# A change to a kernel

A Trainium2 kernel in raw Bass for eight cores. Each change is traced through the code before it is run; then its result is given, and at the end why.

## The inputs

The reference program's inputs, by name, type and shape, before any split over the cores:

~~~text
x: float32 [16, 128, 256]
ctx_512: float32 [16, 128, 64]
L0_xattn_Wc: float32 [256, 256]
L0_xattn_bc: float32 [256]
L0_ffn_gate_w: float32 [8, 256]
L0_ffn_w1: float32 [8, 256, 176]
L0_ffn_w3: float32 [8, 256, 176]
L0_ffn_w2: float32 [8, 176, 256]
L0_ffn_sw1: float32 [256, 352]
L0_ffn_sw3: float32 [256, 352]
L0_ffn_sw2: float32 [352, 256]
L1_ffn_router_w: float32 [256, 32]
L1_ffn_router_bias: float32 [32]
L1_ffn_w_gate: float32 [32, 256, 128]
L1_ffn_w_up: float32 [32, 256, 128]
L1_ffn_w_down: float32 [32, 128, 256]
L1_ffn_sw_gate: float32 [256, 256]
L1_ffn_sw_up: float32 [256, 256]
L1_ffn_sw_down: float32 [256, 256]
L2_xattn_Wq: float32 [256, 256]
L2_xattn_Wkv_expand: float32 [512, 64]
L2_xattn_Wout: float32 [256, 256]
L2_ffn_w_gate_up: float32 [2048, 256]
L2_ffn_w_proj: float32 [256, 1024]
L3_ffn_gate_w: float32 [8, 256]
L3_ffn_gate_bias: float32 [8]
L3_ffn_shared_gw: float32 [704, 256]
L3_ffn_shared_dw: float32 [256, 352]
L3_ffn_up_w: float32 [8, 352, 256]
L3_ffn_down_w: float32 [8, 256, 176]
~~~

## The kernel

This version passes the check below. Parts that the changes do not touch are left out, as marked.

~~~python
from collections import namedtuple
from contextlib import ExitStack
import numpy as np
import concourse.bass as bass
from concourse import mybir
from concourse.alu_op_type import AluOpType as ALU
F32 = mybir.dt.float32
F32R = mybir.dt.float32r
BF16 = mybir.dt.bfloat16
ACT = mybir.ActivationFunctionType
AX = mybir.AxisListType.X
CORES = 8
P = 128
NT = 2
T = NT * P
D = 256
KD = D // P
CD = 64
UNITS = 2 * NT
# ... lines 20 to 25 left out
STRIP = 32
class Attention:
    def __init__(self, name, index, d, ng, own_kv, src, to_x, stats, keys, step):
        self.name, self.index, self.d, self.ng, self.slot = name, index, d, ng, P // ng
# ... lines 30 to 35 left out
        self.unit, self.step = UNITS * index, step
ATT = {
    "A0": Attention("A0", 0, 16, 2, False, "x", False, 0, "A0", 0),
    "A1": Attention("A1", 1, 8, 4, False, "x", True, 2, "A1", 8),
    "A2": Attention("A2", 2, 16, 2, True, "q", False, None, "A2", 24),
    "A3": Attention("A3", 3, 8, 4, False, "x", True, 6, "A1", 32),
}
def order(ng):
    res = [("T", 0, 0), ("K", 3, 0), ("F", 0, 0), ("F", 0, 1), ("T", 1, 0), ("K", 1, 0)]
    res += [e for s in range(2, ng) for e in (("F", 0, s), ("K", 1, 0))] + [("F", 1, 0), ("R", 0, 0), ("K", 1, 0), ("F", 1, 1)]
    for n in range(UNITS):
        beside = [("F", 1, s) for s in range(2, ng)] + [("T", 2, 0)] if n == 0 else []
        beside += [("R", n + 1, 0)] if n + 1 < UNITS else []
        beside += [("F", n + 2, s) for s in range(ng)] + [("T", n + 3, 0)] if n + 2 < UNITS else []
        each = -(-len(beside) // ng)
        for s in range(ng):
            res += [("S", n, s)] + [e for e in beside[s * each:(s + 1) * each] if e[1] < UNITS]
# ... lines 53 to 56 left out
            if s == 1 and n:
                res.append(("O", n - 1, 0))
    return res + [("P", UNITS - 1, ng - 1), ("O", UNITS - 1, 0)]
# ... lines 60 to 65 left out
def with_quant(stages, chunks, start):
# ... lines 67 to 69 left out
    at = [start + round(j * (len(stages) - 1 - start) / n) for j in range(n)]
    res = []
    for i, e in enumerate(stages):
        res.append(e)
        for j in range(n):
            if at[j] == i:
# ... lines 76 to 78 left out
def with_second_product(stages):
    return [("T", 0, 0), ("W", 0, 0)] + stages[1:]
# ... lines 81 to 83 left out
N_TQ = (N_GU + 8 * D) // TQ_C
# ... lines 85 to 87 left out
TQ_F0, TQ_A1, TQ_F1 = 3, 0, 7
BEFORE_A2 = TQ_F0 + TQ_A1 + TQ_F1
ORDER = {"A0": with_others(order(2), [("H", i, 0) for i in range(SPLIT_IN_A0)] + [("L", 0, 0)], H_START, H_EVERY),
         "A1": with_others(with_quant(order(4), range(TQ_F0, TQ_F0 + TQ_A1), 4), [("H", i, 0) for i in F1_EARLY], 18, 12),
         "A2": with_quant(with_second_product(order(2)), range(BEFORE_A2, N_TQ), 0), "A3": with_others(order(4), [("H", i, 0) for i in F3_EARLY], 8, 12)}
TURNED = {a: [e[:2] for e in ORDER[a] if e[0] in ("T", "R", "O", "Qs")] for a in ORDER}
# ... lines 94 to 99 left out
NBQ = 8
W_UP, W_DOWN, W_C = KD * P, 2 * KD * P, 2 * KD * P + D
class Experts:
    def __init__(self, blocks, step, w, stats, route):
        self.n, self.step, self.w, self.stats, self.route = blocks, step, w, stats, route
F0 = Experts(NB8, 0, 0, 1, 0)
F1 = Experts(NB32, NB8, NB8, 3, 1)
F2 = Experts(NBQ, NB8 + NB32, None, 5, None)
F3 = Experts(NB8, NB8 + NB32 + NBQ, NB8 + NB32, 7, 2)
FFN = {"F0": F0, "F1": F1, "F2": F2, "F3": F3}
NW = 2 * NB8 + NB32
IDLE_START, IDLE_KEYS = 9, 3
# ... lines 112 to 118 stand in the diff
LAG = 2
AHEAD = RING - LAG - 1
HALF_E = 32
GRAIN = 16
TURN_AT = 4
EARLY = range(AHEAD, RING)
def blocks_of_step(n):
    between, after, downs = [], [], []
    spread, down = 2, 2
# ... lines 128 to 147 left out
def weighed(f):
    return f in (F0, F3)
LIN_N = {"gate0": 8, "router1": 32, "gate3": 8, "wc": 256, "wq": 256, "wkv": 512, "wout": 256}
LIN_K = {k: 1 if k == "wkv" else KD for k in LIN_N}
LIN_AT = {k: sum(LIN_N[j] * LIN_K[j] for j in list(LIN_N)[:i]) for i, k in enumerate(LIN_N)}
LW_C = sum(LIN_N[k] * LIN_K[k] for k in LIN_N)
ROUTER_C = LIN_AT["wc"]
TURNS = ["wc", "F0", "F1", "wq", "wout", "F2", "F3"]
TURN_LN = {"F0": 1, "F1": 3, "wq": 4, "F2": 5, "F3": 7}
PRODUCTS = ["wc", "F0", "F1", "wq", "wout", "F3"]
ROUTER = {"F0": "gate0", "F1": "router1", "F3": "gate3"}
FIRST_TILE_EARLY = ("F1", "F3")
# ... lines 160 to 163 left out
KEYS2_UNITS = range(KEYS2_AT + 4, KEYS2_AT + 4 + 3 * UNITS, 3)
SEMAPHORES = (
    "ld_x0 ld_x1 ld_c ld_b ld_lw st_out0 st_out1 const ident mask pad lwh lwl chain "
    "bn ag ve rs ep "
    "ln_xn ln_t ln_hi ln_lo ln_mm ln_out wcb "
    "re wgt wts wtt wtk sel sw "
    "kx kt k2 vu kv_t kv_hi kv_mm kv_out ku_hi ku ku_t k2own "
    "axn qh qhi qlo tq q1 f mx rq q2 st ex pv ot tb rd on o qpad "
    "w0 w1 w2 w3 d0 d1 d2 d3 d4 d5 d6 d7 whi wlo gate gu sil mul wb ah al dn y ones sq sg ss ms rms acc half xhalf "
# ... lines 173 to 179 stand in the diff
        eng.wait_ge(semaphore, value)
def build(nc, x, ctx, lw, bias_c, bias_r, bias_g, wb, qw, out):
    stack = ExitStack()
    with stack:
        def sb(name, shape, dt=F32, where=stack):
            return where.enter_context(nc.sbuf_tensor(name, shape, dt))
        X = sb("X", [P, NT, D])
        CTX = sb("CTX", [P, NT, CD])
        XN = sb("XN", [P, NT, D])
        AO = sb("AO", [P, NT, D])
        XT = sb("XT", [P, 2, KD, T], F32R)
        LW = sb("LW", [P, LW_C])
        RW = sb("RW", [P, 2, ROUTER_C], F32R)
        XW = sb("XW", [P, KD, T])
        CT = sb("CT", [CD, T])
# ... lines 195 to 197 left out
        WD = sb("WD", [P, RING, D])
        IDENT = sb("IDENT", [P, P])
# ... lines 200 to 206 left out
        BC = sb("BC", [P, D])
# ... lines 208 to 215 left out
        WTS = sb("WTS", [P, NT, P], F32R)
        WT = sb("WT", [P, T], F32R)
# ... lines 218 to 226 left out
        QX = sb("QX", [P, UNITS, BANK], F32R)
        KS1 = {"A1": sb("KS1_A1", [P, UNITS, 4 * P], F32R)}
        VU = {"A1": sb("VU_A1", [P, UNITS, 4, STRIP])}
        WQ = sb("WQ", [P, N_GU + NBQ * D], F32R)
        KU = sb("KU", [P, 2, BANK], F32R)
        KK = sb("KK", [P, NT, D])
        KX = KU[:, 0]
        with ExitStack() as first_keys:
            KS1["A0"] = sb("KS1_A0", [P, UNITS, 2 * P], F32R, first_keys)
            VU["A0"] = sb("VU_A0", [P, UNITS, 2, STRIP], F32, first_keys)
        KS2 = sb("KS2", [P, UNITS, 4, 2, P], F32R)
        VU["A2"] = sb("VU_A2", [P, UNITS, 8, STRIP])
# ... lines 239 to 243 left out
        SIL = sb("SIL", [P, 3, T])
        AV = sb("AV", [P, HELD, T])
        AH = sb("AH", [P, 3, T], F32R)
        AL = sb("AL", [P, 3, T], F32R)
        sb("UNUSED", [P, 10 * BANK - (9 + HELD) * T])
        QA = sb("QA", [P, 2, TQ_C])
        QU, QG, QS, QD, QM = (sb(f"Q{n}", [P, 2, TQ_C], BF16) for n in "UGSDM")
        SQ = sb("SQ", [P, 2, T])
        SQ_SUM = sb("SQ_SUM", [P, T])
        B = [stack.enter_context(nc.psum_tensor(f"B{i}", [P, BANK], F32)) for i in range(8)]
        S = Semaphores(*(stack.enter_context(nc.semaphore(n)) for n in SEMAPHORES))
        WSEM = (S.w0, S.w1, S.w2, S.w3)
        DSEM = (S.d0, S.d1, S.d2, S.d3, S.d4, S.d5, S.d6, S.d7)
        def step_of(idx):
            return idx if idx < F3.w else idx + NBQ
        def turn_at(name):
            return NT * TURNS.index(name)
        def turn_bank(name, t):
            return B[(6 if name in FFN else 0) + t]
        def low_at(name):
            return NT * [n for n in TURNS if n in FFN].index(name)
        def xn_at(name):
            return NT * list(TURN_LN).index(name)
        def mm_at(name):
            return sum(1 if p in FFN else NT for p in PRODUCTS[:PRODUCTS.index(name)])
        def out_at(name):
            return sum(NT for p in PRODUCTS[:PRODUCTS.index(name)] if p not in FFN)
        def routed_at(f, i):
            return max(0, i - 2) + (NB8 - 2 if f is F3 else 0)
        def low_done(idx):
            return S.wlo, idx + 1
        def tokens(t):
            return bass.ts(t, P)
# ... lines 277 to 279 left out
            return view.rearrange("p (g j d) -> p j g d", g=a.ng, j=4)
        def turned_before(a, k):
            stage, n = TURNED[a.name][k - 2]
            return {"T": S.q1, "R": S.q2, "O": S.o, "Qs": S.q_s}[stage], (0 if stage == "Qs" else a.unit) + n + 1
        def quant_stages(f, i):
            if f not in QUANT_AT:
                return []
            steps, first = QUANT_AT[f]
            return [(stage, first + steps.index(i - late)) for stage, late in QUANT_STEPS if i - late in steps]
        def router_bank(name):
# ... lines 290 to 295 stand in the diff
        @block.sync
        def _(sp):
            sp.dma_start(X[:, 0], x[0]).then_inc(S.ld_x0, 16)
            sp.dma_start(CTX[:], ctx.rearrange("b p d -> p b d")).then_inc(S.ld_c, 16)
            sp.dma_start(X[:, 1], x[1]).then_inc(S.ld_x1, 16)
            def weights(idx):
                if idx >= RAW:
                    sp.wait_ge(*low_done(idx - RAW))
                sp.dma_start(WS[:, idx % RAW], wb[idx][:, 0:W_DOWN]).then_inc(WSEM[idx % RAW], 16)
# ... lines 305 to 308 left out
            def quant_load(c):
                ge(sp, S.q_g, c - 1)
                sp.dma_start(QA[:, c % 2], qw[:, bass.ts(c, TQ_C)]).then_inc((S.ld_q0, S.ld_q1)[c % 2], 16)
            for idx in range(RAW):
                weights(idx)
            sp.dma_start(LW[:], lw).then_inc(S.ld_lw, 16)
# ... lines 315 to 317 left out
            for idx in range(RAW, NW):
# ... lines 319 to 326 left out
                for c in range(2, N_TQ):
                    before = c - 2
                    if before < TQ_F0:
                        after = QUANT_AT[F0][0][before] + 3 + AHEAD + RAW
                    elif before < TQ_F0 + TQ_A1:
                        after = F0.n - 1 + AHEAD + RAW
                    elif before < BEFORE_A2:
                        after = F1.w + QUANT_AT[F1][0][before - TQ_F0 - TQ_A1] + 3 + AHEAD + RAW
                    else:
                        after = F1.w + F1.n - 1 + AHEAD + RAW
# ... lines 337 to 346 left out
        def _(pool):
# ... lines 348 to 352 left out
            def identity():
                const(nc.gpsimd.memset(IDENT[:], 0.0))
                nc.gpsimd.affine_select(out=IDENT[:], in_=IDENT[:], compare_op=ALU.not_equal, fill=1.0, base=0,
                                        pattern=[[-1, P]], channel_multiplier=1).then_inc(S.ident, 1)
                const(nc.gpsimd.memset(HALF[:], -0.5))
            def causal_mask(n):
                held, of_query, of_key = ((KK, 1, -1), (AO, -1, 1))[n]
# ... lines 360 to 367 left out
            def zero_keys(name):
                nc.gpsimd.memset(KS1[name][:].bitcast(F32), 0.0).then_inc(S.pad, 1)
                const(nc.gpsimd.memset(VU[name][:], 0.0))
            def values(name):
                a = ATT[name]
                pool.wait_ge(S.ld_c, 16)
                of_ctx = CTX[:].rearrange("p b (u g d) -> p (b u) g d", u=2, g=a.ng)
                nc.gpsimd.memset(VU[name][:, :, :, a.d:a.d + 1], 1.0)
                nc.gpsimd.tensor_copy(VU[name][:, :, :, 0:a.d], of_ctx).then_inc(S.vu, 1)
            def own_values_zero():
                a = ATT["A2"]
                const(nc.gpsimd.memset(VU["A2"][:], 0.0))
                nc.gpsimd.memset(VU["A2"][:, :, :, a.d:a.d + 1], 1.0).then_inc(S.vu, 1)
            def own_keys_zero(n):
                done = nc.gpsimd.memset(KS2[:, n].bitcast(F32), 0.0)
                if n == UNITS - 1:
                    done.then_inc(S.pad, 1)
            def housekeeping(i):
                if i == HOUSE_AT:
                    pool.wait_ge(S.o, UNITS)
# ... lines 388 to 393 left out
                if 0 <= i - HOUSE_AT - 3 < UNITS:
                    own_keys_zero(i - HOUSE_AT - 3)
            def own_keys(n):
                a, b, u, k = ATT["A2"], n // 2, n % 2, n % 2
                src, dst = heads(KK[:, b, bass.ts(u, P)], a), slots(KU[:, k], a)
                if n == 0:
                    pool.wait_ge(S.kt, 2)
                    pool.wait_ge(S.kv_mm, NT)
                    nc.gpsimd.memset(KU[:].bitcast(F32), -1.0).then_inc(S.pad, 1)
                    pool.wait_ge(S.pad, 4)
                pool.wait_ge(S.kv_out, b + 1)
# ... lines 405 to 410 left out
            def query_pads(a):
                ge(pool, S.rq, a.unit)
                for n in range(UNITS):
                    last = nc.gpsimd.memset(slots(QX[:, n], a)[:, :, :, a.rows:].bitcast(F32), 0.0)
                last.then_inc(S.qpad, 1)
            def split_low(idx):
                pool.wait_ge(S.whi, idx + 1)
                for half in range(2):
                    cols = bass.ts(half, W_UP)
# ... lines 420 to 422 left out
            def routers_low():
                pool.wait_ge(S.lwh, 1)
                nc.gpsimd.tensor_tensor(RW[:, 1], LW[:, 0:ROUTER_C], RW[:, 0].bitcast(F32), ALU.subtract).then_inc(S.lwl, 1)
# ... lines 426 to 448 left out
            def beside_attention(a):
                for stage, n, _ in ORDER[a]:
# ... lines 451 to 455 left out
                    if (a, stage, n) == ("A1", "O", 1):
                        root(3, 0)
            def group_ones():
                nc.gpsimd.memset(GROUP[:], 0.0).then_inc(S.group, 1)
                for g in range(P // TQ_G):
                    pool.wait_ge(S.group, g + 1)
                    nc.gpsimd.memset(GROUP[bass.ts(g, TQ_G), bass.ts(g, TQ_G)], 1.0).then_inc(S.group, 1)
                pool.wait_ge(S.group, 1 + P // TQ_G)
            def experts(f):
                for i in range(f.n):
# ... lines 466 to 468 left out
                    if f is F0:
                        housekeeping(i)
                    if f is F1:
                        if i in KEYS2_UNITS:
                            own_keys(KEYS2_UNITS.index(i))
            identity()
            query_pads(ATT["A0"])
# ... lines 476 to 483 left out
            pool.wait_ge(S.qh, UNITS)
            for t in range(NT):
                nc.gpsimd.tensor_tensor(X[:, t], X[:, t], BC[:], ALU.add).then_inc(S.wcb, 1)
            zero_keys("A1")
            values("A1")
# ... lines 489 to 491 left out
            pool.wait_ge(S.ln_xn, xn_at("F0") + NT)
# ... lines 493 to 498 left out
            experts(F0)
            query_pads(ATT["A1"])
            for t in range(NT):
                root(2, t)
            beside_attention("A1")
            root(3, 1)
            experts(F1)
            query_pads(ATT["A2"])
            for t in range(NT):
                root(4, t)
            beside_attention("A2")
# ... lines 510 to 514 left out
            query_pads(ATT["A3"])
# ... lines 516 to 521 left out
            experts(F3)
        @block.scalar
        def _(act):
            def split_high(idx):
# ... lines 526 to 528 left out
                nc.scalar.copy(WH[:, idx % RING], WS[:, idx % RAW]).then_inc(S.whi, 1)
            def routers_high():
                act.wait_ge(S.ld_lw, 16)
                nc.scalar.copy(RW[:, 0], LW[:, 0:ROUTER_C]).then_inc(S.lwh, 1)
            def keys(name, bank):
                a = ATT[name]
                act.wait_ge(S.kt, key_index(name) + 1)
                act.wait_ge(S.pad, key_index(name) + 1)
                for g in range(a.ng):
                    row = slice(g * a.slot, g * a.slot + a.rows + 1)
                    last = nc.scalar.copy(KS1[name][row, :, bass.ts(g, P)],
                                          bank[row].rearrange("p (n k) -> p n k", n=UNITS))
# ... lines 541 to 547 left out
            def rounded_mask(n):
                act.wait_ge(S.mask, 2)
                nc.scalar.copy((MQ, MK)[n][:], (KK, AO)[n][:].rearrange("p t d -> p (t d)")).then_inc(S.mask, 1)
            def high(name, *tiles):
                for t in tiles or range(NT):
                    act.wait_ge(S.ln_t, turn_at(name) + t + 1)
                    nc.scalar.copy(XT[:, 0, :, tokens(t)] if name in FFN else XW[:, :, tokens(t)], turn_bank(name, t)[:, 0:D].rearrange("p (c q) -> p c q", c=KD)).then_inc(S.ln_hi, 1)
            def query_high(a, xbase, n):
                b, u = n // 2, n % 2
                if n == 0:
                    act.wait_ge(S.qpad, a.index + 1)
                if a.src == "x":
                    act.wait_ge(S.axn, xbase + n + 1)
                    src = XN[:, b, bass.ts(u, P)]
                else:
                    act.wait_ge(S.ln_out, out_at("wq") + b + 1)
                    src = AO[:, b, bass.ts(u, P)]
                nc.scalar.copy(slots(QX[:, n], a)[:, :, :, 2 * a.d:3 * a.d], heads(src, a)).then_inc(S.qhi, 1)
# ... lines 566 to 575 left out
            def attention(a, xbase=None):
                query_high(a, xbase, 0)
                if a.index == 0:
                    keys("A0", B[0])
                for stage, n, s in ORDER[a.name]:
                    u0, q0 = a.unit + n, a.step + n * a.ng
                    if stage == "T":
                        act.wait_ge(S.tq, u0 + 1)
                        if n >= 2:
                            act.wait_ge(S.f, q0 - a.ng)
                        nc.scalar.copy(QXT1[:, n % 2], B[4 + TURNED[a.name].index(("T", n)) % 2][:]).then_inc(S.q1, 1)
                        if n + 1 < UNITS:
                            query_high(a, xbase, n + 1)
                    if stage == "R":
                        act.wait_ge(S.rq, u0 + 1)
# ... lines 591 to 596 stand in the diff
                        nc.scalar.activation(EX[:, (q0 + s) % 4], B[2 + s % 2][:], ACT.Exp, scale=a.scale).then_inc(S.ex, 1)
                    if stage == "P" and s == a.ng - 1:
                        act.wait_ge(S.pv, q0 + a.ng)
                        if n >= 2:
                            act.wait_ge(S.tb, u0 - 1)
                        nc.scalar.copy(OT[:, n % 2, 0:a.ng * P], B[6 + n % 2][:, 0:a.ng * P]).then_inc(S.ot, 1)
                    quant(stage, n)
                    if stage == "H":
                        split_high(n)
                    if stage == "L":
                        routers_high()
            def exponentials(f):
                if f is F0:
                    act.wait_ge(S.re, 1)
                    nc.scalar.activation(R8[1][:], R8[0][:], ACT.Exp).then_inc(S.ep, 1)
                else:
                    act.wait_ge(S.ln_mm, mm_at("F1" if f is F1 else "F3") + 1)
# ... lines 614 to 631 stand in the diff
                    act.wait_ge(S.pad, 3)
                    a = ATT["A2"]
                    for g in range(a.ng):
                        row = slice(g * a.slot, (g + 1) * a.slot)
                        last = nc.scalar.copy(KS2[row, n, :, g], B[7][row].rearrange("p (j k) -> p j k", j=4))
                    last.then_inc(S.k2own, 1)
            def experts(f):
                def silu(i):
                    n = f.step + i
                    act.wait_ge(S.gate, n + 1)
                    ge(act, S.mul, n - 2)
                    nc.scalar.activation(SIL[:, n % 3], B[n % 2][:, 0:T], ACT.Silu).then_inc(S.sil, 1)
                def hidden_high(i):
# ... lines 645 to 649 left out
                    nc.scalar.copy(AH[:, n % 3], AV[:, n % HELD]).then_inc(S.ah, 1)
                def token_weights():
                    turned = 1 if f is F0 else 2
                    act.wait_ge(S.wtt, turned)
                    nc.scalar.copy(WT[:], B[4][:, 0:T]).then_inc(S.wtk, 1)
                for i in range(f.n):
                    silu(i)
                    if f is F0 and SPLIT_IN_WC + i < RING:
                        split_high(SPLIT_IN_WC + i)
                    if f is F2:
# ... lines 660 to 667 left out
                    if f is F0 and i == KEYS1_AT:
                        keys("A1", B[5])
                    if f is F0 and i in MASKS_AT:
                        rounded_mask(MASKS_AT.index(i))
                    for stage, c in quant_stages(f, i):
                        quant(stage, c)
                    if f is F1:
                        own_keys(i - KEYS2_AT)
                if f is F2:
                    hidden_high(f.n - 1)
            act.wait_ge(S.ident, 1)
            nc.scalar.copy(IDENTR[:], IDENT[:]).then_inc(S.ident, 1)
            attention(ATT["A0"], 0)
            high("wc")
            for idx in range(SPLIT_IN_A0, SPLIT_IN_WC):
                split_high(idx)
            high("F0")
            exponentials(F0)
# ... lines 686 to 692 stand in the diff
            first_exp(1)
            high("wq", 1)
            attention(ATT["A2"])
            first_silu()
            high("wout")
            high("F2")
            experts(F2)
            first_exp(2)
            attention(ATT["A3"], 2 * UNITS)
            high("F3")
            exponentials(F3)
            experts(F3)
        @block.vector
        def _(dve):
# ... lines 707 to 722 left out
            def keys(name):
                a, j = ATT[name], key_index(name)
                kx = KX.rearrange("p (c s) -> p c s", s=a.slot)
                of_ctx = CTX[:].rearrange("p b (c d) -> p (b c) d", d=a.d)
# ... lines 727 to 733 left out
            def turn(name):
                if name in TURN_LN and name not in FIRST_TILE_EARLY:
                    for t in range(NT):
                        normalise(TURN_LN[name], t, slice(0, D), S.ln_xn)
                for t in range(NT):
                    if name in FIRST_TILE_EARLY and t:
                        normalise(TURN_LN[name], t, slice(0, D), S.ln_xn)
                    low_part(name, t)
            def query_source(t):
                dve.wait_ge(S.ln_mm, mm_at("wq") + t + 1)
                nc.vector.tensor_copy(AO[:, t], B[2 + t][:, 0:D]).then_inc(S.ln_out, 1)
            def low_part(name, t):
                dve.wait_ge(S.ln_hi, turn_at(name) + t + 1)
                hi = XT[:, 0, :, tokens(t)]
                nc.vector.tensor_tensor(XT[:, 1, :, tokens(t)], turn_bank(name, t)[:, 0:D].rearrange("p (c q) -> p c q", c=KD),
                                        hi.bitcast(F32), ALU.subtract).then_inc(S.ln_lo, 1)
            def product(name, stats_of=None):
                for t in range(NT):
                    dve.wait_ge(S.ln_mm, mm_at(name) + t + 1)
                    got = B[2 + t][:, 0:D]
                    if name == "wc":
# ... lines 755 to 778 left out
            def route_of_8(f, part):
                r0, r1, r5 = R8[0][:], R8[1][:], R8[5][:]
                soft = f is F0
                if part == 0 and soft:
                    dve.wait_ge(S.ln_mm, mm_at("F0") + 1)
# ... lines 784 to 803 left out
            def weights_in_two(v, at, n):
                high, low = WTS[:, :, at:at + n], WTS[:, :, HALF_E + at:HALF_E + at + n]
                link(nc.vector.tensor_copy(high, v))
                nc.vector.tensor_tensor(low, v, high.bitcast(F32), ALU.subtract).then_inc(S.wgt, 1)
# ... lines 808 to 837 left out
            def queries(a, n):
                b, cols = n // 2, bass.ts(n % 2, P)
# ... lines 840 to 845 left out
                else:
                    src = heads(AO[:, b, cols], a)
                    dve.wait_ge(S.ln_out, out_at("wq") + b + 1)
                    nc.vector.tensor_copy(qx[:, :, :, 0:a.d], src).then_inc(S.qh, 1)
                dve.wait_ge(S.qh, a.unit + n + 1)
                nc.vector.tensor_tensor(qx[:, :, :, a.d:2 * a.d], src, qx[:, :, :, 0:a.d].bitcast(F32),
                                        ALU.subtract).then_inc(S.qlo, 1)
            def quant(stage, c, bank=None, by_dve=False):
# ... lines 854 to 871 left out
                if stage == "Qo":
                    dve.wait_ge(S.q_k, c + 1)
                    dve.wait_ge(S.q_g, c + 1)
                    nc.vector.tensor_tensor(WQ[:, bass.ts(c, TQ_C)], QM[:, k], QG[:, k], ALU.mult).then_inc(S.q_out, 1)
            def attention(a, to_stats=None, before=None):
                if not a.own_kv:
                    dve.wait_ge(S.qpad, a.index + 1)
# ... lines 879 to 882 left out
                on = a.index // 2 * UNITS
                for stage, n, s in ORDER[a.name]:
                    u0, q0 = a.unit + n, a.step + n * a.ng
# ... lines 886 to 894 left out
                    if stage == "O":
                        b, cols = n // 2, bass.ts(n % 2, P)
                        if a.to_x and n == 2:
                            dve.wait_ge(S.qhi, a.unit + 2)
                            normalise(to_stats, 0, slice(0, D), S.ln_xn)
                        dve.wait_ge(S.tb, u0 + 1)
                        bank = B[4 + TURNED[a.name].index(("O", n)) % 2]
# ... lines 902 to 916 left out
                    if stage == "Qs":
                        quant("Qs", n, B[4 + TURNED[a.name].index(("Qs", n)) % 2])
# ... lines 919 to 921 left out
            def experts(f, to_stats=None):
                def mul(i):
# ... lines 924 to 927 left out
                    nc.vector.tensor_tensor(AV[:, n % HELD], B[2 + n % 2][:, 0:T], SIL[:, n % 3], ALU.mult).then_inc(S.mul, 1)
                def weigh(i):
# ... lines 930 to 932 left out
                    nc.vector.tensor_tensor(AV[:, n % HELD], B[4][:, 0:T], AV[:, n % HELD], ALU.mult).then_inc(S.sw, 1)
# ... lines 934 to 942 left out
                def add(i):
# ... lines 944 to 948 left out
                    for t in range(NT):
                        got = B[4 + n % 2][:, bass.ts(t, D)]
# ... lines 951 to 956 left out
                def route(part):
                    if f is F1:
                        route_of_32(f, part)
                    elif f is not F2:
                        route_of_8(f, part)
                route(0)
                if f is not F2:
                    route(1)
                for i in range(f.n):
# ... lines 966 to 975 left out
                    if f is F2 and i >= 1:
                        low(i - 1)
                    if f is F2 and i >= 2:
                        gather(i - 1)
                    if f is F1:
# ... lines 981 to 984 left out
                    if f is F0 and i == KEYS1_AT - 1:
                        keys("A1")
                    for stage, c in quant_stages(f, i):
                        if stage in ("Qs", "Qd", "Qr", "Qo"):
                            quant(stage, c, B[5 if f is F0 else 6], True)
                if f is F2:
                    low(f.n - 1)
                if f is F1:
                    add(f.n - LAG - 1)
                    dve.wait_ge(S.y, f.n - LAG)
                    for t in range(NT):
                        for i in range(f.n - LAG, f.n):
                            dve.wait_ge(S.dn, f.step + i + 1)
                            last = nc.vector.scalar_tensor_tensor(out=X[:, t], in0=down_bank(i)[:, bass.ts(t, D)],
# ... lines 999 to 1002 left out
                        if t:
                            normalise(to_stats, 0, slice(0, D), S.ln_xn)
# ... lines 1005 to 1007 left out
                if f is F2:
# ... lines 1009 to 1013 left out
            def finish(f, t, to_stats):
                at = NT * (F0, F2, F3).index(f) + t
                if t:
                    dve.wait_ge(S.dn, f.step + f.n)
                else:
                    dve.wait_ge(S.half, at // NT + 1)
                if f is F2:
                    dve.wait_ge(S.rms, t + 1)
                    done = nc.vector.scalar_tensor_tensor(out=X[:, t], in0=B[6 + t][:, 0:D], scalar=RI[:, t:t + 1],
                                                          in1=X[:, t], op0=ALU.mult, op1=ALU.add)
                else:
                    done = nc.vector.tensor_tensor(X[:, t], B[6 + t][:, 0:D], X[:, t], ALU.add)
                done.then_inc(S.acc, 1)
                if to_stats:
                    dve.wait_ge(S.acc, at + 1)
# ... lines 1029 to 1036 left out
            attention(ATT["A0"])
            product("wc", 1)
            turn("F0")
            experts(F0, 2)
            attention(ATT["A1"], 3, F0)
            turn("F1")
            experts(F1, 4)
            normalise(TURN_LN["wq"], 1, slice(0, D), S.ln_xn)
            query_source(0)
            dve.wait_ge(S.qpad, ATT["A2"].index + 1)
            queries(ATT["A2"], 0)
            queries(ATT["A2"], 1)
            query_source(1)
            attention(ATT["A2"])
            product("wout", 5)
            turn("F2")
            experts(F2, 6)
            attention(ATT["A3"], 7, F2)
            turn("F3")
            experts(F3)
# ... lines 1057 to 1062 stand in the diff
            def keys(name, bank):
                j = key_index(name)
                pe.wait_ge(S.kx, j + 1)
                for n in range(UNITS):
                    last = nc.tensor.transpose(bank[:, tokens(n)], KX[:, tokens(n)].bitcast(F32), IDENT[:])
                last.then_inc(S.kt, 1)
            def turn(name, *tiles):
                for t in tiles or range(NT):
                    if name not in FIRST_TILE_EARLY and t == (name in ("wc", "wout")):
                        keep_clock(IDLE_TURN[name], B[1] if name in FFN or name == "wq" else B[3], IDENTR[:], KS1["A0" if name in ("wc", "F0") else "A1"][:, 0])
                    if name in TURN_LN:
                        pe.wait_ge(S.ln_xn, xn_at(name) + t + 1)
                        src = XN
                    else:
                        a = ATT["A0" if name == "wc" else "A2"]
                        pe.wait_ge(S.o, a.unit + 2 * t + 2)
                        src = AO
                    for c in range(KD):
# ... lines 1081 to 1086 stand in the diff
                        keep_clock(2, B[1], IDENTR[:], KS1["A0" if name == "F0" else "A1"][:, 0])
            def router(name, *tiles):
                n, at = LIN_N[ROUTER[name]], LIN_AT[ROUTER[name]]
                pe.wait_ge(S.lwl, 1)
                for t in tiles:
                    res = router_bank(name)[:, bass.ts(t, n)]
                    for part in range(2):
                        pe.wait_ge((S.ln_hi, S.ln_lo)[part], (turn_at, low_at)[part](name) + t + 1)
                        for c in range(KD):
                            x, w = XT[:, part, c, tokens(t)], bass.ds(at + c * n, n)
# ... lines 1097 to 1102 left out
            def product(name, *tiles):
                pe.wait_ge(S.ld_lw, 16)
                n = LIN_N[name]
                for t in tiles or range(NT):
                    pe.wait_ge(S.ln_hi, turn_at(name) + t + 1)
                    res = B[2 + t][:, 0:n]
                    for c in range(KD):
                        w = bass.ds(LIN_AT[name] + c * n, n)
                        last = nc.tensor.matmul(res, XW[:, c, tokens(t)], LW[:, w], start=c == 0, stop=c == KD - 1)
# ... lines 1112 to 1116 left out
            def attention(a):
                def turned(stage, n):
                    k = TURNED[a.name].index((stage, n))
# ... lines 1120 to 1122 left out
                def queries(stage, n, signal):
                    bank = turned(stage, n)
                    for j in range(4):
                        last = nc.tensor.transpose(bank[:, tokens(j)], QX[:, n, tokens(j)].bitcast(F32), IDENT[:])
                    last.then_inc(signal, 1)
                def for_maxima(n, s):
                    pe.wait_ge(S.q1, a.unit + n + 1)
# ... lines 1130 to 1133 left out
                    for i in range(jn):
                        j = s * jn + i
                        keys = KS2[:, n, j].rearrange("p g k -> p (g k)") if a.own_kv else KS1[a.keys][:, n]
                        last = nc.tensor.matmul(B[s % 2][:, bass.ts(i, w)], QXT1[:, n % 2, tokens(j)], keys,
                                                start=not a.own_kv, stop=True, skip_group_check=a.own_kv)
                    last.then_inc(S.f, 1)
                def scores(n, s):
                    q0 = a.step + n * a.ng
                    ge(pe, S.ex, q0 + s - 1)
                    if not a.own_kv:
                        last = nc.tensor.matmul(B[2 + s % 2][:], KS1[a.keys][:, n, tokens(s)], QXT2[:, n % 2], start=True, stop=True)
                    else:
                        nc.tensor.matmul(B[2 + s % 2][:], IDENTR[:], MK[:], start=True, stop=False, skip_group_check=True)
                        for j in range(4):
                            last = nc.tensor.matmul(B[2 + s % 2][:, tokens(j)], KS2[:, n, j, s], QXT2[:, n % 2, tokens(j)],
                                                    start=False, stop=True, skip_group_check=True)
                    last.then_inc(S.st, 1)
# ... lines 1151 to 1156 stand in the diff
                        values_of = VU[a.keys][:, n, 4 * s + j if a.own_kv else s]
                        last = nc.tensor.matmul(B[6 + n % 2][bass.ts(j, STRIP), tokens(s)], values_of, EX[:, (q0 + s) % 4, tokens(j)],
                                                start=True, stop=True, skip_group_check=True)
                    last.then_inc(S.pv, 1)
                pe.wait_ge(S.k2, a.keys == "A1" and 2 or 1)
                pe.wait_ge(S.vu, {"A0": 1, "A1": 2, "A2": 3}[a.keys])
                for stage, n, s in ORDER[a.name]:
                    if stage == "T":
                        pe.wait_ge(S.qlo, a.unit + n + 1)
                        pe.wait_ge(S.qhi, a.unit + n + 1)
                        queries("T", n, S.tq)
# ... lines 1168 to 1172 left out
                    elif stage == "S":
                        pe.wait_ge(S.q2, a.unit + n + 1)
# ... lines 1175 to 1181 left out
                    elif stage == "W":
                        product("wq", 1)
                    elif stage == "K":
                        keep_clock(n, B[6 if a.own_kv else 3], IDENTR[:], KS1["A1" if a.index else "A0"][:, 0])
                    elif stage == "O":
                        bank = turned("O", n)
                        if n == UNITS - 1:
                            keep_clock(IDLE_LAST, B[1], IDENTR[:], KS1["A1" if a.index else "A0"][:, 0])
                        pe.wait_ge(S.ot, a.unit + n + 1)
                        for g in range(a.ng):
# ... lines 1192 to 1206 stand in the diff
                    pe.wait_ge(S.kv_out, NT)
                    ge(pe, S.k2own, n)
                    for j in range(4):
                        last = nc.tensor.transpose(B[7][:, tokens(j)], KU[:, n % 2, tokens(j)].bitcast(F32), IDENT[:])
                    last.then_inc(S.ku_t, 1)
            def experts(name):
                f = FFN[name]
                def gate_up(i):
                    n = f.step + i
                    if f is F2:
                        pe.wait_ge(S.q_out, N_TQ)
                    else:
                        pe.wait_ge(*low_done(f.w + i))
                        k = (f.w + i) % RING
                    ge(pe, S.sil, n - 1)
                    if i == 0 and f is not F2:
                        router(name, *range(name in FIRST_TILE_EARLY, NT))
                    for bank, side, signal in ((B[n % 2], 0, S.gate), (B[2 + n % 2], 1, S.gu)):
                        if side == 1:
                            if weighed(f):
# ... lines 1227 to 1232 stand in the diff
                            if i == 0 and side == 0:
                                pe.wait_ge((S.ln_hi, S.ln_lo)[part], (turn_at, low_at)[part](name) + NT)
                            for c in range(KD):
                                x, first, final = XT[:, part, c], part == 0 and c == 0, part == 1 and c == KD - 1
                                if f is F2:
                                    w = WQ[:, bass.ts((2 * c + side) * NBQ + i, P)]
                                    last = nc.tensor.matmul(bank[:, 0:T], w, x, start=first, stop=final)
                                    continue
                                at = bass.ds(side * W_UP + c * P, P)
                                last = nc.tensor.matmul(bank[:, 0:T], WH[:, k, at], x, start=first, stop=final)
                                if part == 0:
                                    nc.tensor.matmul(bank[:, 0:T], WL[:, k, at], x, start=False, stop=False)
                        last.then_inc(signal, 1)
                def weights_turned():
                    pe.wait_ge(S.wgt, f.route + 1)
                    for t in range(NT):
                        last = nc.tensor.transpose(B[4][:, tokens(t)], WTS[:, t].bitcast(F32), IDENT[:])
                    last.then_inc(S.wtt, 1)
                def weights_to_units(i):
                    if i == 2:
                        pe.wait_ge(S.wtk, 1 if f is F0 else 2)
                        pe.wait_ge(S.sel, 1)
                    ge(pe, S.sw, routed_at(f, i))
                    nc.tensor.matmul(B[4][:, 0:T], SEL8[:, bass.ts(i, P)], WT[:], start=True, stop=True).then_inc(S.wb, 1)
                def down(i):
                    n = f.step + i
                    if f is F2:
                        pe.wait_ge(S.al, i + 1)
                        w = WQ[:, bass.ds(N_GU + i * D, D)]
                        for t in range(NT):
                            res = B[6 + t][:, 0:D]
                            nc.tensor.matmul(res, AH[:, n % 3, tokens(t)], w, start=i == 0, stop=False)
                            last = nc.tensor.matmul(res, AL[:, n % 3, tokens(t)], w, start=False, stop=i == f.n - 1)
                        last.then_inc(S.dn, 1)
                        return
                    if f is not F1 and i >= 2:
# ... lines 1269 to 1273 left out
                    if f is F1:
                        ge(pe, S.y, i - 1)
                    for t in range(NT):
                        hidden = AV[:, n % HELD, tokens(t)]
                        if f is F1:
                            last = nc.tensor.matmul(B[4 + n % 2][:, bass.ts(t, D)], hidden, WD[:, idx % RING], start=True, stop=True)
                        else:
                            last = nc.tensor.matmul(B[6 + t][:, 0:D], hidden, WD[:, idx % RING], start=i == 0, stop=i == f.n - 1)
                    last.then_inc(S.dn, 1)
                def squares():
                    pe.wait_ge(S.sg, f.n - 2)
                    for t in range(NT):
                        nc.tensor.matmul(B[4 + t][:, 0:2], SQ_SUM[:, tokens(t)], ONES[:], start=True, stop=False)
                    pe.wait_ge(S.sq, f.n)
                    for t in range(NT):
                        last = nc.tensor.matmul(B[4 + t][:, 0:2], SQ[:, (f.n - 1) % 2, tokens(t)], ONES[:], start=False, stop=True)
                    last.then_inc(S.ss, 1)
                def last_downs():
                    for t in range(NT):
                        for i in range(f.n - 1 - LAG, f.n):
                            n = f.step + i
                            if f is F2:
# ... lines 1296 to 1299 left out
                                w, res = WQ[:, bass.ds(N_GU + i * D, D)], B[6 + t][:, 0:D]
                                nc.tensor.matmul(res, AH[:, n % 3, tokens(t)], w, start=False, stop=False)
                                last = nc.tensor.matmul(res, AL[:, n % 3, tokens(t)], w, start=False, stop=i == f.n - 1)
                            else:
# ... lines 1304 to 1307 left out
                                last = nc.tensor.matmul(B[6 + t][:, 0:D], AV[:, n % HELD, tokens(t)], WD[:, idx % RING],
# ... lines 1309 to 1313 left out
                if f is F2:
                    keep_clock(2, B[1], IDENTR[:], KS1["A1"][:, 0])
                behind = LAG + 1 if f is F2 else LAG
                for i in range(f.n + behind):
# ... lines 1318 to 1322 left out
                    if weighed(f) and i >= f.n - 1 or f is F2 and i >= f.n:
                        if i == (f.n - 1 if weighed(f) else f.n):
                            last_downs()
                    elif f is not F2:
# ... lines 1327 to 1332 left out
                    if f is F0 and i == KEYS1_AT:
                        ge(pe, S.q_s, sum(1 for j in QUANT_AT[F0][0] if j + 1 < KEYS1_AT))
                        keys("A1", B[5])
                    for stage, c in quant_stages(f, i):
                        if stage == "Qs":
                            if f is F0 and i >= KEYS1_AT:
                                pe.wait_ge(S.k2, 2)
                            elif f is F0:
                                pe.wait_ge(S.re, 1)
                            else:
                                pe.wait_ge(S.kv_out, NT)
                            ge(pe, S.q_s, c)
                            quant(c, B[5 if f is F0 else 6])
                    if f is F1:
                        own_keys(i - KEYS2_AT)
            pe.wait_ge(S.ones, 1)
            of_ones = XT[:, 0].rearrange("p c t -> p (c t)")
# ... lines 1350 to 1355 stand in the diff
            product("wc")
            turn("F0")
            experts("F0")
            keep_clock(IDLE_ATT["A1"], B[1], IDENTR[:], KS1["A1"][:, 0])
            attention(ATT["A1"])
            turn("F1")
            experts("F1")
            turn("wq", 0)
            keep_clock(IDLE_WQ, B[6], IDENTR[:], KS1["A1"][:, 0])
            product("wq", 0)
            turn("wq", 1)
            keep_clock(IDLE_WQ, B[6], IDENTR[:], KS1["A1"][:, 0])
            pe.wait_ge(S.mask, 4)
            attention(ATT["A2"])
            turn("wout")
            product("wout")
            turn("F2")
            experts("F2")
            keep_clock(IDLE_ATT["A3"], B[1], IDENTR[:], KS1["A1"][:, 0])
            attention(ATT["A3"])
            turn("F3")
            experts("F3")
def _tiles(w):
    return w.reshape(-1, P, w.shape[1]).transpose(1, 0, 2)
def _blocks(gate, up, down):
    n = -(-gate.shape[1] // P)
    res = np.zeros((n, P, W_C), np.float32)
    def padded(w):
        full = np.zeros((n * P, D), np.float32)
        full[:w.shape[0]] = w
        return full
    for at, w in ((0, gate), (W_UP, up)):
        sides = padded(w.T).reshape(n, P, KD, P)
        res[:, :, at:at + KD * P] = sides.transpose(0, 3, 2, 1).reshape(n, P, KD * P)
    res[:, :, W_DOWN:] = padded(down).reshape(n, P, D)
    return res
def _wide(w):
    return w.transpose(1, 0, 2).reshape(D, -1)
def layout(i):
    lin = {"gate0": i["L0_ffn_gate_w"].T, "wc": i["L0_xattn_Wc"].T, "router1": i["L1_ffn_router_w"],
           "wq": i["L2_xattn_Wq"].T, "wkv": i["L2_xattn_Wkv_expand"].T, "wout": i["L2_xattn_Wout"].T,
           "gate3": i["L3_ffn_gate_w"].T}
    lw = np.zeros((P, LW_C), np.float32)
    for k, w in lin.items():
        c, n = LIN_AT[k], LIN_N[k] * LIN_K[k]
        if k == "wkv":
            lw[0:CD, c:c + n] = w
# ... lines 1403 to 1405 left out
    w0 = _blocks(cat([i["L0_ffn_sw1"], _wide(i["L0_ffn_w1"])], 1), cat([i["L0_ffn_sw3"], _wide(i["L0_ffn_w3"])], 1),
                 cat([i["L0_ffn_sw2"], i["L0_ffn_w2"].reshape(-1, D)]))
    w1 = _blocks(cat([i["L1_ffn_sw_gate"], _wide(i["L1_ffn_w_gate"])], 1), cat([i["L1_ffn_sw_up"], _wide(i["L1_ffn_w_up"])], 1),
                 cat([i["L1_ffn_sw_down"], i["L1_ffn_w_down"].reshape(-1, D)]))
    e3, s3 = i["L3_ffn_up_w"].transpose(0, 2, 1), i["L3_ffn_shared_gw"].T
    w3 = _blocks(cat([s3[:, SHARED:], _wide(e3[:, :, 0:EI])], 1), cat([s3[:, 0:SHARED], _wide(e3[:, :, EI:])], 1),
                 cat([i["L3_ffn_shared_dw"].T, i["L3_ffn_down_w"].transpose(0, 2, 1).reshape(-1, D)]))
    qw = cat([_tiles(i["L2_ffn_w_gate_up"].T).reshape(P, -1), _tiles(i["L2_ffn_w_proj"].T).reshape(P, -1)], 1)
    return {"lw": lw, "bias_c": i["L0_xattn_bc"], "bias_r": i["L1_ffn_router_bias"], "bias_g": i["L3_ffn_gate_bias"],
            "wb": cat([w0, w1, w3]), "qw": qw}
def kernel(**inputs):
# ... lines 1417 to 1424 left out
    out = nc.dram_tensor("out", (NT, P, D), F32, kind="ExternalOutput").ap()
# ... lines 1426 to 1428 left out
~~~

## The check

Each version is built for the chip and then run in the instruction-level simulator with its race detector on. The run must end, and the outputs must be finite and agree with the reference within bounds. A version can fail by a data race, a semaphore race, a deadlock, NaN or inf, wrong values, a read of memory that it has not written, or a refusal by the build. The simulator fills memory that was never written with NaN and refuses most reads of bytes that still belong to an earlier tile.

## Change 1, to the kernel above

~~~diff
--- before.py
+++ after.py
@@ -112,7 +112,7 @@
 IDLE_ATT = {"A1": 8, "A3": 16}
 IDLE_LAST = 3
 IDLE_WQ = 4
-IDLE_TURN = {"wc": 2, "F0": 13, "F1": 9, "wq": 8, "wout": 2, "F2": 13, "F3": 9}
+IDLE_TURN = {"wc": 2, "F0": 13, "F1": 1, "wq": 8, "wout": 2, "F2": 13, "F3": 9}
 RAW, RING = 4, 8
 HELD = 6
 DOWN_BEHIND = 3
@@ -173,7 +173,7 @@
     "ld_q0 ld_q1 group q_a q_g q_sum q_s q_d q_m q_r q_k q_out"
 ).split()
 Semaphores = namedtuple("Semaphores", SEMAPHORES)
-QUANT_AT = {F0: (range(3, 3 + 3 * TQ_F0, 3), 0), F1: ((7, 11, 14, 17, 20, 23, 26), TQ_F0 + TQ_A1)}
+QUANT_AT = {F0: (range(3, 3 + 3 * TQ_F0, 3), 0), F1: ((5, 8, 12, 15, 19, 22, 26), TQ_F0 + TQ_A1)}
 QUANT_STEPS = (("Qa", 0), ("Qg", 1), ("Qs", 1), ("Qd", 2), ("Qr", 3), ("Qo", 4))
 def ge(eng, semaphore, value):
     if value > 0:
@@ -290,6 +290,8 @@
             return B[3 if name in FIRST_TILE_EARLY else 5]
         def down_bank(i):
             return B[4 + i % 2]
+        def own_bank(t):
+            return B[4 + (TURNED["A1"].index(("O", UNITS - 1)) + 1) % 2 if t else 2]
         def key_index(name):
             return {"A0": 0, "A1": 1}[name]
         block = stack.enter_context(nc.Block())
@@ -591,6 +593,9 @@
                         if n >= 2:
                             act.wait_ge(S.st, q0 - a.ng)
                         nc.scalar.copy(QXT2[:, n % 2], B[4 + TURNED[a.name].index(("R", n)) % 2][:]).then_inc(S.q2, 1)
+                        if a.index == 0 and n == 0:
+                            act.wait_ge(S.kv_t, 1)
+                            nc.scalar.copy(CT[:], B[7][0:CD, 0:T]).then_inc(S.kv_hi, 1)
                     if stage == "S":
                         act.wait_ge(S.st, q0 + s + 1)
                         ge(act, S.pv, q0 + s - 3)
@@ -614,18 +619,15 @@
                     n = 32 if f is F1 else 8
                     of_all = router_bank("F1" if f is F1 else "F3")[:, 0:NT * n].rearrange("p (t n) -> p t n", t=NT)
                     nc.scalar.activation((RT if f is F1 else R8)[0][:], of_all, ACT.Exp, scale=-1.0).then_inc(S.ep, 1)
+            def own_values():
+                a = ATT["A2"]
+                act.wait_ge(S.vu, 3)
+                for t in range(NT):
+                    act.wait_ge(S.kv_mm, t + 1)
+                    of_v = own_bank(t)[:, D:].rearrange("p (u h d) -> p u h d", u=2, d=a.d)
+                    nc.scalar.copy(VU["A2"][:, 2 * t:2 * t + 2, :, 0:a.d], of_v)
+                    nc.scalar.copy(KK[:, t], own_bank(t)[:, 0:D]).then_inc(S.kv_out, 1)
             def own_keys(at):
-                if at == 0:
-                    act.wait_ge(S.kv_t, 1)
-                    nc.scalar.copy(CT[:], B[6][0:CD, 0:T]).then_inc(S.kv_hi, 1)
-                if at == 3:
-                    a = ATT["A2"]
-                    act.wait_ge(S.vu, 3)
-                    for t in range(NT):
-                        act.wait_ge(S.kv_mm, t + 1)
-                        of_v = B[6 + t][:, D:].rearrange("p (u h d) -> p u h d", u=2, d=a.d)
-                        nc.scalar.copy(VU["A2"][:, 2 * t:2 * t + 2, :, 0:a.d], of_v)
-                        nc.scalar.copy(KK[:, t], B[6 + t][:, 0:D]).then_inc(S.kv_out, 1)
                 if at + KEYS2_AT - 4 in KEYS2_UNITS:
                     n = KEYS2_UNITS.index(at + KEYS2_AT - 4)
                     act.wait_ge(S.ku_t, n + 1)
@@ -686,7 +688,9 @@
             experts(F0)
             first_exp(0)
             attention(ATT["A1"], UNITS)
-            high("F1")
+            high("F1", 0)
+            own_values()
+            high("F1", 1)
             exponentials(F1)
             experts(F1)
             high("wq", 0)
@@ -1057,6 +1061,11 @@
             finish(F3, 1, None)
         @block.tensor
         def _(pe):
+            def own_products():
+                pe.wait_ge(S.kv_hi, 1)
+                w = bass.ds(LIN_AT["wkv"], LIN_N["wkv"])
+                for t in range(NT):
+                    nc.tensor.matmul(own_bank(t)[:], CT[:, tokens(t)], LW[0:CD, w], start=True, stop=True).then_inc(S.kv_mm, 1)
             def keep_clock(n, bank, by, of):
                 for _ in range(n):
                     nc.tensor.matmul(bank[:, 0:of.shape[1]], by, of, start=True, stop=True)
@@ -1081,6 +1090,8 @@
                         last = nc.tensor.transpose(turn_bank(name, t)[:, tokens(c)], src[:, t, tokens(c)], IDENT[:])
                     last.then_inc(S.ln_t, 1)
                     if t == 0 and name in FIRST_TILE_EARLY:
+                        if name == "F1":
+                            own_products()
                         keep_clock(IDLE_TURN[name], B[1], IDENTR[:], KS1["A1"][:, 0])
                         router(name, 0)
                     elif name in FFN and (t == 0 or name == "F2"):
@@ -1151,6 +1162,8 @@
                 def values(n, s):
                     q0 = a.step + n * a.ng
                     pe.wait_ge(S.ex, q0 + s + 1)
+                    if a.index == 0 and n == 1 and s == 0:
+                        pe.wait_ge(S.kv_hi, 1)
                     if s == 0 and n >= 2:
                         pe.wait_ge(S.ot, a.unit + n - 1)
                     for j in range(4):
@@ -1192,15 +1205,6 @@
                             last = nc.tensor.transpose(bank[:, tokens(g)], OT[:, n % 2, tokens(g)], IDENT[:])
                         last.then_inc(S.tb, 1)
             def own_keys(at):
-                if at == 0:
-                    for t in range(NT):
-                        last = nc.tensor.transpose(B[6][0:CD, tokens(t)], CTX[:, t], IDENT[:])
-                    last.then_inc(S.kv_t, 1)
-                if at == 2:
-                    pe.wait_ge(S.kv_hi, 1)
-                    w = bass.ds(LIN_AT["wkv"], LIN_N["wkv"])
-                    for t in range(NT):
-                        nc.tensor.matmul(B[6 + t][:], CT[:, tokens(t)], LW[0:CD, w], start=True, stop=True).then_inc(S.kv_mm, 1)
                 if at + KEYS2_AT - 3 in KEYS2_UNITS:
                     n = KEYS2_UNITS.index(at + KEYS2_AT - 3)
                     pe.wait_ge(S.ku, n + 1)
@@ -1227,6 +1231,8 @@
                                 for b in BETWEEN[i]:
                                     weights_to_units(b)
                             ge(pe, S.mul, n - 1)
+                            if i == 0 and f is F1:
+                                pe.wait_ge(S.kv_out, NT)
                             if i == 1 and name in FIRST_TILE_EARLY:
                                 pe.wait_ge(S.ep, f.route + 1)
                         for part in range(2):
@@ -1350,6 +1356,9 @@
             keep_clock(IDLE_START, B[1], XT[:, 0, 0, 0:P], of_ones)
             pe.wait_ge(S.ident, 2)
             keys("A0", B[0])
+            for t in range(NT):
+                last = nc.tensor.transpose(B[7][0:CD, tokens(t)], CTX[:, t], IDENT[:])
+            last.then_inc(S.kv_t, 1)
             keep_clock(IDLE_KEYS, B[1], XT[:, 0, 0, 0:P], of_ones)
             attention(ATT["A0"])
             turn("wc")
~~~

### Trace

1. Hunks in order.
 - `IDLE_TURN["F1"]` goes 9→1: dummy matmuls into B[1].
 - `QUANT_AT[F1]` gets new steps.
 - `own_bank(t)` is a new PSUM choice.
 - ACT copies B[7] to CT at A0's stage R0 and increments `kv_hi`.
 - ACT `own_values` replaces two branches of `own_keys`. It reads `own_bank` and writes VU["A2"] and KK, with `vu`, `kv_mm` and `kv_out`.
 - ACT's main sequence now runs `high("F1", 0)`, `own_values()`, `high("F1", 1)`.
 - PE `own_products` reads CT and LW, writes `own_bank` and increments `kv_mm`; `turn("F1")` calls it after tile 0.
 - PE `values` gains a `kv_hi` wait at A0 n=1 s=0, and two branches of PE `own_keys` go.
 - PE's up product of F1 block 0 waits `kv_out`.
 - PE transposes CTX into B[7] at the start and increments `kv_t`.

2. Quant steps 5, 8, 12, 15, 19, 22, 26. There are seven, matching `TQ_F1` = 7. The stages of one chunk run at +0..+4, so the last is at 30. The smallest gap is 3, as before, so at most one chunk is at each stage in any trip. Chunk 3 runs Qa at 5, Qs at 6 and Qo at 9; chunk 4 starts at 8, so its Qa meets chunk 3's Qr, as neighbours three apart did already. The load in sync reads the same table. PE's Qs still waits `S.kv_out, NT`, now met early. Nothing wrong appears here.

3. CTX transposes. Can PE read CTX before its DMA lands? PE has passed `pe.wait_ge(S.kx, j + 1)` in `keys("A0", B[0])`, and KX is built by DVE from CTX. DVE's own `ld_c` wait is in unprinted lines. Output `B[7][0:CD, tokens(t)]` is 64 partitions by 256 fp32 columns, one bank, the removed form with the bank changed.

4. B[7] in A0. F uses B[0..1], S uses B[2..3], T/R/O use B[4..5], and values use `B[6 + n % 2]`. Values n=0 goes to B[6]; n=1 is the first in B[7], and its s=0 waits `kv_hi` 1. ACT gives that at R0, after `kv_t`, which PE issued before attention. ACT's R0 needs only `rq` of unit 0, a stage earlier in PE's order than values(1,0). No cycle; CT is complete before B[7] is overwritten.

5. `own_products` operands. CT is covered by `pe.wait_ge(S.kv_hi, 1)`, and LW by `pe.wait_ge(S.ld_lw, 16)` in `product("wc")`, earlier on the same engine. The output is [128, 512] fp32, exactly 2 KiB: legal.

6. Which banks? The expression parses as `B[(4 + (idx + 1) % 2) if t else 2]`, so tile 0 goes to B[2]. For tile 1, `order(4)` by hand gives:
 - the prefix has T0, T1, R0;
 - n=0 has 9 entries beside it, 3 per s: T2, then R1, then T3;
 - n=1: R2 at s=0, O0 after s=1;
 - n=2: R3, O1;
 - n=3: O2, then O3 at the end.
 
 TQ_A1 = 0, so no Qs. TURNED["A1"] is T0 T1 R0 T2 R1 T3 R2 O0 R3 O1 O2 O3. O3 has index 11 and bank B[5]; `own_bank(1)` is B[4], the bank of O2 (index 10).

7. B[2]: its last user is scores n=3, s=2, read by ACT's Exp. PE's values(3, 3) waits `S.ex, q0 + 4`, which covers that read. The next writer is an F1 up product; block 0's now waits `kv_out` NT, after ACT has read both tiles. Router F1 uses B[3]. Clear.

8. B[4]: has DVE finished reading O2's transposes when PE writes tile 1 there? The reader is DVE at stage O n=2, through `bank = B[4 + TURNED[a.name].index(("O", n)) % 2]`. Its completion shows in `S.o`, as `turned_before` states. O3 takes index 11, and `TURNED[a.name][k - 2]` is index 9, O1: that wait covers O1, not O2. The call is in unprinted lines, but k-2 is what the function returns.

9. What else does PE wait for before `own_products`? O3's `S.ot, a.unit + 4` is signalled by ACT after `pv` and `tb`, both PE semaphores. Scores and values of unit 3 wait `q2` and `ex` from ACT; every F stage precedes O2. Then `turn("F1")` waits `S.ln_xn, xn_at("F1") + 1`, which is 3.

10. Does the third `ln_xn` lie behind the O2 read? F0's turn supplies the first two. The third is `normalise(to_stats, 0, ..., S.ln_xn)`, called by DVE at `if a.to_x and n == 2`, printed above `dve.wait_ge(S.tb, u0 + 1)` and above the choice of `bank`. So DVE signals tile 0 before it even waits for O2's transposes. Only tile 1's `ln_xn` is behind the O2 read, and PE calls `own_products` at t == 0. `kv_hi` dates from A0 and orders nothing here.

11. The first matmul into B[4] therefore has no printed order against DVE's read of O2. Usually DVE is ahead, since PE still runs scores, values and O3, but that is timing, and the shortened dummy run comes after `own_products` anyway. The Trainium skill's PSUM page says that two engines on one bank and quadrant at once is a collision, and that PSUM must be guarded by bank. Before the change, B[4] had no such writer this early: the removed products went to B[6..7] inside F1.

12. Remaining places. `own_values` waits `vu` 3 for VU["A2"]'s zeroing and ones. KK held a mask, read by ACT's own `rounded_mask` in F0; PE has since waited ACT's later `q1` and `q2` in A1, and ACT waits PE's `kv_mm` before it overwrites KK. Pool waits `kv_out, b + 1` before reading KK. ACT's `high("F1", 1)` sits behind `kv_mm`, which PE gives before the router, so no cycle: PE's `router(name, 0)` needs only tile 0's high and low parts. B[6] for Qs and B[7] for own keys in F1 come after `ln_lo` NT in block 0's gate. Clear.

13. Ranking: the unordered PE write of B[4] against DVE's read of O2 is the one fault found, and it exists on every schedule as missing order, although timing may hide a real overlap. The left-out lines of `turned` and of stage S could hold an extra `S.o` wait, but nothing printed suggests one. The forecast is a data race on a PSUM bank.

Verdict before the run: it fails with a data race (chance of passing: 20 in 100).

### Result

The version failed with a data race.

~~~text
PsumBankConflict: PSUM bank conflict (core 0): PE WRITE(B4) and the earlier DVE READ(B4) both use PSUM bank 4, partitions 0-31, and nothing orders them: the earlier instruction is DVE instruction #164 and engine PE is only synchronized with DVE instructions through #162.
Prior Instruction I-1907 : DVE TensorTensor wait:S[rd]>=7 out=[dt.float32@ON_set:[[256, 128], [1, 128]]] in=[dt.float32@B4_set:[[512, 128], [32, 16], [1, 8]], dt.float32@RD_set:[[32, 128], [1, 16], [0, 8]]] op=AluOpType.mult  update:S[on]++1
Current Instruction I-3618 :  PE Matmult out=[dt.float32@B4_set:[[512, 128], [1, 512]]] in=[dt.float32@LW_set+1120:[[2144, 64], [1, 512]], dt.float32@CT_set+128:[[256, 64], [1, 128]]] start_tensor_calc=True stop_tensor_calc=True tile_size=(64, 128) tile_position=(0, 0)  update:S[kv_mm]++1
~~~

## Trying a fix

Steps 8 to 11 found this fault. DVE #164, waiting rd 7, is the read of O2's transposes in B4; I-3618 is tile 1's own product. PE knows DVE only through #162, likely tile 0's `ln_xn` signal. A wait on S.o for O2, count 4 + 3 = 7, is missing before that product.

~~~diff
--- before.py
+++ after.py
@@ -1066,4 +1066,6 @@
                 w = bass.ds(LIN_AT["wkv"], LIN_N["wkv"])
                 for t in range(NT):
+                    if t:
+                        pe.wait_ge(S.o, ATT["A1"].unit + UNITS - 1)
                     nc.tensor.matmul(own_bank(t)[:], CT[:, tokens(t)], LW[0:CD, w], start=True, stop=True).then_inc(S.kv_mm, 1)
             def keep_clock(n, bank, by, of):
~~~

S.o at 7 is the count that `turned_before` gives for O2, so DVE's B[4] read is complete before tile 1's product. O2 needs only `tb` and earlier signals, all issued by PE before this wait, so no cycle appears. O3's later increment follows the counted ones. The main risk is a second fault, hidden so far, in the moved copies or the new quant steps; the printed waits for B[2], B[6] and B[7] look complete. Chance of passing: 86 in 100.

The patched version passed the check.

The run confirms that O2's wait closes the race with no cycle; the patched version was not run on a chip. The patch cures the fault and keeps the change; it gives up the overlap of tile 1's product with the rest of O2 on DVE. The forecast's "all issued by PE" is false: DVE also waits `S.qhi, a.unit + 2`, which ACT increments. PE waited for that count before T1. The increment of `S.o` stands in left-out lines: the message shows the read of B[4] incrementing `on`, so that `S.o` at 7 comes after the read rests on `turned_before` and on the passing run. The new quant steps passed, untested alone.

## Why change 1 failed

The rule that decides the case is that accesses of two engines to one PSUM bank and quadrant must be ordered, as the message says ("nothing orders them"); the Trainium skill's PSUM page gives the ground: two engines on one bank and quadrant at once collide, with wrong data and error status. Before the change, the products used B[6 + t] inside F1, away from O2's bank, and block 0's gate had already waited for both tiles' `ln_lo`. A chip is exposed whenever timing lets the two accesses overlap; not run.

The trace in hindsight. The forecast was right, for the right cause. Steps 6, 8 and 10 decided it.

Step 12 is false in "needs only tile 0's high and low parts": `router` also has `pe.wait_ge(S.lwl, 1)`. F0's router has already met that wait, so no cycle follows and the conclusion stands. Step 1 is also false in saying that `own_values` replaces two branches of ACT's `own_keys`: it replaces only the `at == 3` branch, and the `at == 0` copy into CT moved to stage R0 of A0, as the same step lists separately. Nothing in the forecast rests on it.

Steps 8 and 13 rested on the unprinted body of `turned` and of stage S. The failing run settles that doubt: no hidden `S.o` wait ordered the pair. The patched version passed with that wait added.

To carry over. When a product is moved earlier into a reused PSUM bank, find the bank's last reader and check that some wait of the writer, directly or through other engines, rests on an increment made by that read or by a later compute instruction or drain of the reader's engine. An increment made by a step placed before the read does not cover it.
